# A change to a kernel

A Trainium2 kernel in Tile. Each change is traced through the code before it is run; then its result is given, and at the end why.

## The inputs

From the reference program:

~~~python
kernel_name = 'mk_xattn_ffn_d1_seqx_r2_228e2e'
~~~

The reference program's inputs, by name, type and shape:

~~~text
x: float32 [8, 1024, 1024]
ctx_2048: float32 [8, 64, 1024]
mask_BxS2_bk0: bool [8, 64]
L0_ffn_weight: float32 [1024, 1024]
L0_ffn_lora_A: float32 [8, 16, 1024]
L0_ffn_lora_B: float32 [8, 1024, 16]
L0_ffn_router_w: float32 [8, 1024]
~~~

## The kernel

This version passes the check below.

~~~python
import math
from contextlib import ExitStack
import concourse.bass as bass
import concourse.tile as tile
from concourse import mybir
from concourse.bass import ts
from concourse.masks import make_identity
from concourse._compat import with_exitstack
F32 = mybir.dt.float32
U32 = mybir.dt.uint32
U8 = mybir.dt.uint8
AF = mybir.ActivationFunctionType
ALU = mybir.AluOpType
AX = mybir.AxisListType
P = 128
EPS = 1e-5
NEG = 1e30
SCALING = 2.0
@with_exitstack
def kernel_body(
    ctx: ExitStack,
    tc: tile.TileContext,
    x: bass.AP,
    mem: bass.AP,
    mask: bass.AP,
    w_t: bass.AP,
    ar_t: bass.AP,
    lb: bass.AP,
    out: bass.AP,
):
    nc = tc.nc
    B, S, D = x.shape
    M = mem.shape[1]
    O = w_t.shape[1]
    ER = lb.shape[0]
    E = ar_t.shape[1] - ER
    R = ER // E
    KD = D // P
    HB = 512
    NH = O // HB
    NT = B * S // P
    TPB = S // P
    QD = D // 4
    NB = 32
    xf = x.rearrange("b s d -> (b s) d")
    of = out.rearrange("b s d -> (b s) d")
    memf = mem.rearrange("b m d -> (b m) d")
    NP = NT // 2
    NQ = NP // 2
    PPB = TPB // 2
    KH = KD // 2
    HK = KH // 2
    HH = HB // 2
    const = ctx.enter_context(tc.tile_pool(name="const", bufs=1))
    xpool = ctx.enter_context(tc.tile_pool(name="xpool", bufs=10))
    ring = ctx.enter_context(tc.tile_pool(name="ring", bufs=6))
    turned = ctx.enter_context(tc.tile_pool(name="turned", bufs=2))
    sums = ctx.enter_context(tc.tile_pool(name="sums", bufs=1))
    memp = ctx.enter_context(tc.tile_pool(name="memp", bufs=2))
    small = ctx.enter_context(tc.tile_pool(name="small", bufs=1))
    dram = ctx.enter_context(tc.tile_pool(name="dram", bufs=3, space=bass.MemoryType.DRAM))
    ps_at = ctx.enter_context(tc.tile_pool(name="ps_at", bufs=1, space=bass.MemoryType.PSUM))
    ps_rt = ctx.enter_context(tc.tile_pool(name="ps_rt", bufs=1, space=bass.MemoryType.PSUM))
    ps_pp = ctx.enter_context(tc.tile_pool(name="ps_pp", bufs=6, space=bass.MemoryType.PSUM))
    mm, tt = nc.tensor.matmul, nc.vector.tensor_tensor
    def bank_of(name: str):
        return ps_pp.tile([P, HB], F32, tag="pp", name=name)
    def load_blocked(dst, rows):
        v = rows.rearrange("(t i) d -> i t d", i=NB)
        for q in range(4):
            nc.sync.dma_start(
                out=dst[q * NB : (q + 1) * NB], in_=v[:, :, q * QD : (q + 1) * QD]
            )
    def transpose_blocked(dst, src):
        nc.vector.transpose(
            dst.rearrange("p k (t i) -> p t k i", i=NB),
            src.rearrange("p t (k i) -> p t k i", i=NB),
        )
    xts, xss, mems = {}, {}, {}
    def load_xs(u: int):
        xss[u] = []
        for r in range(2):
            xs = ring.tile([P, 4, QD], F32, tag="ring", name=f"xs_{u}_{r}")
            load_blocked(xs, xf[(2 * u + r) * P : (2 * u + r + 1) * P, :])
            xss[u].append(xs)
    def load_xt(u: int):
        xts[u] = []
        for r in range(2):
            xt = xpool.tile([P, D], F32, tag="xt", name=f"xt_{u}_{r}")
            nc.sync.dma_start(out=xt, in_=xf[(2 * u + r) * P : (2 * u + r + 1) * P, :])
            xts[u].append(xt)
    def load_mem(b: int, halves=(0, 1)):
        if b not in mems:
            mems[b] = memp.tile([2 * M, D], F32, tag="mem", name=f"mem_{b}")
        for h in halves:
            nc.sync.dma_start(out=mems[b][h * M : (h + 1) * M, :], in_=mem[b])
    art_sb = const.tile([P, KD, ER + E], F32, name="art_sb")
    art_v = ar_t.rearrange("(q k i) c -> q i k c", q=4, i=NB)
    wt_v = w_t.rearrange("(q k i) o -> q i k o", q=4, i=NB)
    blk = {}
    def load_w(kh: int, oh: int):
        w = const.tile([P, KH, HB], F32, name=f"w{kh + 1}{oh + 1}")
        for q in range(4):
            nc.sync.dma_start(
                out=w[q * NB : (q + 1) * NB, :, :],
                in_=wt_v[q][:, kh * KH : (kh + 1) * KH, ts(oh, HB)],
            )
        blk[kh + 1, oh + 1] = w
    load_xt(0)
    load_mem(0, (0,))
    mask_u8 = const.tile([P, B, M], U8, name="mask_u8")
    nc.sync.dma_start(
        out=mask_u8.rearrange("p b m -> p (b m)"),
        in_=mask.rearrange("b m -> (b m)").partition_broadcast(P),
    )
    load_mem(0, (1,))
    for q in range(4):
        nc.sync.dma_start(out=art_sb[q * NB : (q + 1) * NB, :, :], in_=art_v[q])
    load_xt(1)
    load_w(0, 0)
    load_w(1, 1)
    load_w(0, 1)
    lb_sb = const.tile([ER, O], F32, name="lb_sb")
    nc.sync.dma_start(out=lb_sb, in_=lb)
    load_w(1, 0)
    load_xs(2)
    load_xt(2)
    ident = const.tile([P, P], F32, name="ident")
    make_identity(nc, ident)
    eps_sb = const.tile([P, 2], F32, name="eps_sb")
    nc.gpsimd.memset(eps_sb[:, 0:1], EPS)
    nc.gpsimd.memset(eps_sb[:, 1:2], EPS * D)
    iota_e = const.tile([P, 2, E], F32, name="iota_e")
    for e in range(E):
        nc.gpsimd.memset(iota_e[:, :, e : e + 1], float(e))
    biases, valids = {}, {}
    def mask_bias(b: int):
        biases[b] = memp.tile([P, M], F32, tag="bias", name=f"bias_{b}")
        nc.vector.tensor_copy(biases[b], mask_u8[:, b, :])
        valids[b] = memp.tile([P, 1], F32, tag="valid", name=f"valid_{b}")
        nc.vector.tensor_reduce(valids[b], biases[b], AX.X, ALU.max)
        nc.vector.tensor_scalar(biases[b], biases[b], NEG, -NEG, ALU.mult, ALU.add)
    def keep_warm(count: int, src):
        idle = bank_of("idle")
        n = src.shape[-1]
        for _ in range(count):
            mm(idle[:, :n], ident, src, start=True, stop=True)
    def row_stats(mv, src, name: str, parts: int = P):
        st = small.tile([P, D // HB, 6], F32, tag="st", name=f"st_{name}")
        for c in range(D // HB):
            nc.vector.bn_stats(st[:parts, c, :], src[:, ts(c, HB)])
        nc.vector.bn_aggr(mv, st[:parts])
    sts, stds = {}, {}
    def x_sums(u: int):
        sm = small.tile([P, 2, 1], F32, tag="sm", name=f"sm_{u}")
        nm = small.tile([P, 2, 1], F32, tag="nm", name=f"nm_{u}")
        for r in range(2):
            nc.scalar.activation(
                nowhere, xts[u][r], AF.Identity, accum_out=sm[:, r, :]
            )
        nc.scalar.mul(nm, sm, -1.0 / D)
        stds[u] = nm
    def x_squares(u: int):
        ss = small.tile([P, 2, 1], F32, tag="ss", name=f"ss_{u}")
        for r in range(2):
            nc.scalar.activation(
                nowhere, xts[u][r], AF.Square, bias=stds[u][:, r, :],
                accum_out=ss[:, r, :],
            )
        stds[u] = ss
    def x_root(u: int):
        ss = stds[u]
        stds[u] = small.tile([P, 2, 1], F32, tag="std_att", name=f"std_att{u}")
        nc.scalar.activation(stds[u], ss, AF.Sqrt, bias=eps_sb[:, 1:2])
    def x_stats(u: int):
        x_sums(u)
        x_squares(u)
        x_root(u)
    xmv = {}
    def x_stats_vector(u: int, r: int):
        if r == 0:
            xmv[u] = small.tile([P, 2, 2], F32, tag="mv_att", name=f"mv_att{u}", bufs=2)
        row_stats(xmv[u][:, r, :], xts[u][r], f"att{u}_{r}")
    def x_std(u: int):
        mv = xmv.pop(u)
        stds[u] = small.tile([P, 2, 1], F32, tag="std_att", name=f"std_att{u}")
        nc.scalar.activation(
            stds[u], mv[:, :, 1:2], AF.Sqrt, bias=eps_sb[:, 1:2], scale=float(D)
        )
    junk = const.tile([P, D], mybir.dt.bfloat16, name="junk")
    nowhere = junk
    fts = {}
    def f_sums(u: int):
        sm = small.tile([P, 2, 1], F32, tag="smf", name=f"smf_{u}")
        nm = small.tile([P, 2, 1], F32, tag="nmf", name=f"nmf_{u}")
        for r in range(2):
            nc.scalar.activation(
                nowhere, xts[u][r], AF.Identity, accum_out=sm[:, r, :]
            )
        nc.scalar.mul(nm, sm, -1.0 / D)
        fts[u] = nm
    def f_squares(u: int):
        nm = fts[u]
        ss = small.tile([P, 2, 1], F32, tag="ssf", name=f"ssf_{u}")
        for r in range(2):
            nc.scalar.activation(
                nowhere, xts[u][r], AF.Square, bias=nm[:, r, :], accum_out=ss[:, r, :]
            )
        fts[u] = nm, ss
    def f_std(u: int):
        nm, ss = fts[u]
        std = small.tile([P, 2, 1], F32, tag="stdf", name=f"stdf_{u}")
        nc.scalar.activation(std, ss, AF.Sqrt, bias=eps_sb[:, 0:1], scale=1.0 / D)
        fts[u] = nm, std
    def f_rows(u: int):
        nm, std = fts.pop(u)
        rstd = small.tile([P, 2, 1], F32, tag="rstdf", name=f"rstdf_{u}")
        nc.vector.reciprocal(rstd, std)
        nmr = small.tile([P, 2, 1], F32, tag="nmrf", name=f"nmrf_{u}")
        tt(nmr, nm, rstd, ALU.mult)
        for r in range(2):
            h = ring.tile([P, D], F32, tag="ring", name=f"h_{u}_{r}")
            hss.setdefault(u, []).append(h)
            nc.scalar.activation(
                h, xts[u][r], AF.Identity, bias=nmr[:, r, :], scale=rstd[:, r, :]
            )
        norm_send(u)
    def blocked(src):
        return src.rearrange("p (q k i) -> p k q i", q=4, i=NB)
    mcs, mem_ts = {}, {}
    def centre_mem(b: int, chunks: bool):
        m = mems[b]
        if (b, "mv") not in mcs:
            mv = small.tile([P, 2], F32, tag="mv_mem", name=f"mv_mem_{b}", bufs=2)
            row_stats(mv[:M], m[:M], f"mem_{b}", M)
            mcs[b, "mv"] = mv
        mc = ring.tile([P, D], F32, tag="ring", name=f"memc_{b}_{chunks}")
        nc.vector.tensor_scalar(
            mc[:M].rearrange("p (k q i) -> p k q i", q=4, i=NB) if chunks else mc[:M],
            blocked(m[:M]) if chunks else m[:M],
            mcs[b, "mv"][:M, 0:1],
            None,
            ALU.subtract,
        )
        return mc
    def void_mem(b: int):
        nc.scalar.activation(mems[b], mems[b], AF.Identity, scale=valids[b])
    def turn_mem_pe(b: int, chunks: bool):
        mc = centre_mem(b, chunks)
        mt = memp.tile([P, KD, M], F32, tag="memT", name=f"memT_{b}_{chunks}", bufs=1)
        tr = ps_at.tile([P, KD, M], F32, tag="at", name=f"trm_{b}_{chunks}")
        for k in range(KD):
            nc.tensor.transpose(tr[:, k, :], mc[:M, ts(k, P)], ident[:M, :M])
        nc.scalar.copy(mt, tr)
        mem_ts[b, chunks] = mt
    def send_mem(b: int):
        mc = centre_mem(b, False)
        mcs[b] = dram.tile([M, D], F32, tag="md", name=f"md_{b}", bufs=2)
        nc.sync.dma_start(out=mcs[b], in_=mc[:M])
        void_mem(b)
        msr = ring.tile([P, D], F32, tag="ring", name=f"ms_{b}")
        ms = msr[:, : M // NB * QD].rearrange("p (t c) -> p t c", c=QD)
        load_blocked(ms, mcs[b])
        mcs[b, "ms"] = ms
    def turn_mem(b: int):
        mt = memp.tile([P, KD, M], F32, tag="memT", name=f"memT_{b}_True", bufs=1)
        transpose_blocked(mt, mcs[b, "ms"])
        mem_ts[b, True] = mt
    x_ts, scs, ps, pts, ros, hds, hss = {}, {}, {}, {}, {}, {}, {}
    def transpose_pe(parts, src, name: str):
        for c in range(2):
            v = bank_of(f"tr_{name}_{c}").rearrange("p (k i) -> p k i", i=P)
            for k in range(KH):
                nc.tensor.transpose(v[:, k, :], src[:, ts(c * KH + k, P)], ident)
            nc.scalar.copy(parts[c], v)
    def xT_tile(u: int, r: int):
        t = ring.tile([P, KD, P], F32, tag="ring", name=f"xT_{u}_{r}")
        x_ts.setdefault(u, []).append(t)
        return t
    def att_turn_pe(u: int, r: int):
        t = xT_tile(u, r)
        transpose_pe((t[:, :KH, :], t[:, KH:, :]), xts[u][r], f"x{u}_{r}")
    def att_turn(u: int):
        for r in range(2):
            transpose_blocked(xT_tile(u, r), xss[u][r])
    def att_scores(u: int):
        mt = mem_ts[u // PPB, u > 1]
        sct = ps_at.tile([2 * M, P], F32, tag="at", name=f"sct_{u}")
        for k in range(KD):
            for r in range(2):
                mm(
                    sct[r * M : (r + 1) * M, :], mt[:, k, :], x_ts[u][r][:, k, :],
                    start=(k == 0), stop=(k == KD - 1),
                )
        scs[u] = small.tile([2 * M, P], F32, tag="tp", name=f"scts_{u}", bufs=2)
        nc.scalar.copy(scs[u], sct)
    def att_rstd(u: int):
        sts[u] = small.tile([P, 2, 1], F32, tag="rstd_att", name=f"rstd_att{u}")
        nc.vector.reciprocal(sts[u], stds.pop(u))
    def att_sc(u: int):
        sc = ps_at.tile([P, 2, M], F32, tag="at", name=f"sc_{u}")
        nc.tensor.transpose(sc.rearrange("p j m -> p (j m)"), scs.pop(u), ident)
        scs[u] = sc
    def att_exp(u: int):
        b, rstd, sc = u // PPB, sts.pop(u), scs.pop(u)
        s = small.tile([P, 2, M], F32, tag="s", name=f"s_{u}")
        for r in range(2):
            nc.vector.scalar_tensor_tensor(
                s[:, r, :], sc[:, r, :], rstd[:, r, :], biases[b], ALU.mult, ALU.add
            )
        mx = small.tile([P, 2], F32, tag="mx", name=f"mx_{u}")
        nc.vector.tensor_reduce(mx, s, AX.X, ALU.max, negate=True)
        den = small.tile([P, 2], F32, tag="den", name=f"den_{u}")
        for r in range(2):
            nc.scalar.activation(
                s[:, r, :], s[:, r, :], AF.Exp, bias=mx[:, r : r + 1],
                accum_out=den[:, r : r + 1],
            )
        ps[u] = s, den
    def att_divide(u: int):
        s, den = ps[u]
        rden = small.tile([P, 2], F32, tag="rden", name=f"rden_{u}")
        nc.vector.reciprocal(rden, den)
        tt(s, s, rden.unsqueeze(2).to_broadcast([P, 2, M]), ALU.mult)
        ps[u] = s
    def att_turn_p(u: int):
        ptp = ps_at.tile([2 * M, P], F32, tag="at", name=f"ptp_{u}")
        nc.tensor.transpose(ptp, ps.pop(u).rearrange("p j m -> p (j m)"), ident)
        pts[u] = small.tile([2 * M, P], F32, tag="tp", name=f"pt_{u}", bufs=2)
        nc.scalar.copy(pts[u], ptp)
    def att_readout(u: int):
        m = mems[u // PPB]
        for c in range(NH):
            for r in range(2):
                ro = bank_of(f"ro_{u}_{c}_{r}")
                rows = slice(r * M, (r + 1) * M)
                mm(ro, pts[u][rows, :], m[rows, ts(c, HB)], start=True, stop=True)
                ros[u, c, r] = ro
    def att_add_tile(u: int, r: int):
        for c in range(NH):
            add(u, ros.pop((u, c, r)), r, c)
    def att_add(u: int):
        for r in range(2):
            att_add_tile(u, r)
    nst = {}
    def norm_stats(u: int, r: int, at_once: bool = True):
        mv = small.tile([P, 2], F32, tag=f"mv_ffn{r}", name=f"mv_ffn{u}_{r}")
        row_stats(mv, xts[u][r], f"ffn{u}_{r}")
        nst[u, r] = mv
        if at_once:
            norm_std(u, r)
    def norm_std(u: int, r: int):
        mv = nst[u, r]
        std = small.tile([P, 1], F32, tag=f"std_ffn{r}", name=f"std_ffn{u}_{r}")
        nc.scalar.activation(std, mv[:, 1:2], AF.Sqrt, bias=eps_sb[:, 0:1])
        nst[u, r] = mv, std
    def norm_rows(u: int, r: int, here: bool):
        mv, std = nst.pop((u, r))
        rstd = small.tile([P, 1], F32, tag=f"rstd_ffn{r}", name=f"rstd_ffn{u}_{r}")
        nc.vector.reciprocal(rstd, std)
        h = ring.tile([P, D], F32, tag="ring", name=f"h_{u}_{r}")
        hss.setdefault(u, []).append(h)
        if here:
            nc.vector.tensor_scalar(
                h.rearrange("p (k q i) -> p k q i", q=4, i=NB), blocked(xts[u][r]),
                mv[:, 0:1], rstd, ALU.subtract, ALU.mult,
            )
            return
        nmr = small.tile([P, 1], F32, tag=f"nmr{r}", name=f"nmr{u}_{r}")
        nc.vector.scalar_tensor_tensor(nmr, mv[:, 0:1], -1.0, rstd, ALU.mult, ALU.mult)
        nc.scalar.activation(h, xts[u][r], AF.Identity, bias=nmr, scale=rstd)
    def norm_send(u: int):
        hds[u] = dram.tile([2 * P, D], F32, tag="hd", name=f"hd_{u}")
        hs_in, hss[u] = hss[u], []
        for r in range(2):
            nc.sync.dma_start(out=hds[u][r * P : (r + 1) * P, :], in_=hs_in[r])
        for r in range(2):
            hs = ring.tile([P, 4, QD], F32, tag="ring", name=f"hs_{u}_{r}")
            load_blocked(hs, hds[u][r * P : (r + 1) * P, :])
            hss[u].append(hs)
    has, hbs, pas, axls, axwts, sms = {}, {}, {}, {}, {}, {}
    def h_tiles(u: int):
        has[u] = turned.tile([P, 2, KH, P], F32, tag="hA", name=f"hA_{u}")
        hbs[u] = turned.tile([P, 2, KH, P], F32, tag="hB", name=f"hB_{u}", bufs=3)
    def rt_turn_pe(u: int, r: int):
        if r == 0:
            h_tiles(u)
        transpose_pe((has[u][:, r], hbs[u][:, r]), hss[u][r], f"h{u}_{r}")
    def rt_turn_tile(u: int, r: int):
        if r == 0:
            h_tiles(u)
        half = KH * NB
        for t, c in ((has[u], 0), (hbs[u], half)):
            transpose_blocked(t[:, r], hss[u][r][:, :, c : c + half])
    def rt_turn(u: int):
        for r in range(2):
            rt_turn_tile(u, r)
    def rt_low_rank(u: int):
        for r in range(2):
            rt_low_rank_tile(u, r)
    def rt_low_rank_tile(u: int, r: int):
        if r == 0:
            pas[u] = ps_rt.tile([P, 2, ER + E], F32, tag="rt", name=f"pa_{u}")
        pa = pas[u]
        for k in range(KD):
            h = (has[u] if k < KH else hbs[u])[:, r, k % KH, :]
            mm(pa[:, r, :], h, art_sb[:, k, :], start=(k == 0), stop=(k == KD - 1))
        if r == 1:
            axls[u] = small.tile([P, 2, ER + E], F32, tag="axl", name=f"axl_{u}", bufs=1)
            nc.scalar.copy(axls[u], pas.pop(u))
    def rt_top(u: int):
        axl = axls[u]
        top = small.tile([P, 2, 8], F32, tag="top", name=f"top_{u}")
        idx = small.tile([P, 2, 8], U32, tag="idx", name=f"idx_{u}")
        for r in range(2):
            nc.vector.max(top[:, r, :], axl[:, r, ER : ER + E])
        dl = small.tile([P, 2, 1], F32, tag="dl", name=f"dl_{u}")
        tt(dl, top[:, :, 1:2], top[:, :, 0:1], ALU.subtract)
        e2 = small.tile([P, 2, 1], F32, tag="e2", name=f"e2_{u}")
        nc.scalar.activation(e2, dl, AF.Exp)
        for r in range(2):
            nc.vector.max_index(idx[:, r, :], top[:, r, :], axl[:, r, ER : ER + E])
        idf = small.tile([P, 2, 2], F32, tag="idf", name=f"idf_{u}")
        nc.vector.tensor_copy(idf, idx[:, :, 0:2])
        we = small.tile([P, 2, E], F32, tag="we", name=f"we_{u}")
        we2 = small.tile([P, 2, E], F32, tag="we2", name=f"we2_{u}")
        for t, i in ((we, 0), (we2, 1)):
            tt(t, iota_e, idf[:, :, i : i + 1].to_broadcast([P, 2, E]), ALU.is_equal)
        w1 = small.tile([P, 2, 1], F32, tag="w1", name=f"w1_{u}")
        nc.vector.tensor_scalar(w1, e2, 1.0, None, ALU.add)
        nc.vector.reciprocal(w1, w1)
        w2 = small.tile([P, 2, 1], F32, tag="w2", name=f"w2_{u}")
        tt(w2, w1, e2, ALU.mult)
        for t, w in ((we, w1), (we2, w2)):
            tt(t, t, w.to_broadcast([P, 2, E]), ALU.mult)
        tt(we, we, we2, ALU.add)
        for r in range(2):
            ax_e = axl[:, r, :ER].rearrange("p (e r) -> p e r", r=R)
            tt(ax_e, ax_e, we[:, r, :].unsqueeze(2).to_broadcast([P, E, R]), ALU.mult)
    def rt_turn_low_rank(u: int):
        axl = axls.pop(u)
        trw = ps_rt.tile([ER, 2, P], F32, tag="rt", name=f"trw_{u}")
        for r in range(2):
            nc.tensor.transpose(trw[:, r, :], axl[:, r, :ER], ident)
        axwts[u] = small.tile([ER, 2, P], F32, tag="axwt", name=f"axwt_{u}", bufs=2)
        nc.scalar.copy(axwts[u], trw)
    def block_sums(outs, a11, a12, a21, a22):
        s1, s2, s3, s4 = outs
        def one():
            tt(s1, a21, a22, ALU.add)
            tt(s2, s1, a11, ALU.subtract)
        def two():
            tt(s4, a12, s2, ALU.subtract)
            tt(s3, a11, a21, ALU.subtract)
        return one, two
    def rt_sums(u: int):
        sms[u] = sums.tile([P, 2, KH, P], F32, tag="s14", name=f"s14_{u}", bufs=2)
        s2, s3 = [
            sums.tile([P, 2, HK, P], F32, tag=f"s{i}", name=f"s{i}_{u}").rearrange(
                "p h k i -> p (h k) i"
            )
            for i in (2, 3)
        ]
        outs = sss[u] = sms[u][:, 0], s2, s3, sms[u][:, 1]
        ha, hb = has[u], hbs[u]
        for do in block_sums(outs, ha[:, 0], hb[:, 0], ha[:, 1], hb[:, 1]):
            do()
    sss = {}
    w11, w21, w22, w12 = blk[1, 1], blk[2, 1], blk[2, 2], blk[1, 2]
    t2, t3, t4 = [const.tile([P, KH, HB], F32, name=f"t{i}") for i in (2, 3, 4)]
    t1 = w12
    def weight_sums(*todo):
        for k in range(KH):
            for o, x1, x2, op in todo:
                tt(o[:, k, :], x1[:, k, :], x2[:, k, :], op)
    quarters = {}
    def quarter(w, i: int, j: int):
        return w[:, i * HK : (i + 1) * HK, j * HH : (j + 1) * HH]
    def quarter_sums(name: str, w):
        b11, b12, b21, b22 = [quarter(w, i, j) for i in (0, 1) for j in (0, 1)]
        q2, q3, q4 = [
            const.tile([P, HK, HH], F32, name=f"{name}_{i}") for i in (2, 3, 4)
        ]
        tt(q3, b22, b12, ALU.subtract)
        tt(q2, q3, b11, ALU.add)
        tt(b12, b12, b11, ALU.subtract)
        tt(q4, b21, q2, ALU.subtract)
        quarters[name] = b11, b21, b22, b12, q2, q3, q4
    def add(u: int, bank, r: int, c: int):
        xc = xts[u][r][:, ts(c, HB)]
        tt(xc, bank, xc, ALU.add)
    def lora(u: int, bank, r: int, c0: int, n: int):
        mm(bank, axwts[u][:, r, :], lb_sb[:, c0 : c0 + n], start=False, stop=True,
           skip_group_check=True)
    def block(bank, a, w, start: bool, between=None, after: int = 0):
        n = a.shape[1]
        if between and not isinstance(between, dict):
            between = {after: between}
        for k in range(n):
            mm(bank, a[:, k, :], w[:, k, :], start=(start and k == 0), stop=(k == n - 1),
               skip_group_check=True)
            if between and k in between:
                between[k]()
    pps = {}
    def product(u: int, i: int, between=None, after: int = 0):
        if i == 1:
            pps[u] = bank_of(f"b5_{u}") if u < 2 else None, bank_of(f"ch_{u}")
        b5, chain = pps[u]
        if i == 1:
            block(chain, has[u][:, 0], w11, True, between, after)
        elif i == 5:
            block(b5, sms[u][:, 0], t1, True, between, after)
        elif i == 6:
            block(chain, sss[u][1], t2, False, between, after)
        elif i == 7:
            block(chain, sss[u][2], t3, False, between, after)
        else:
            lora(u, chain, 1, HB, HB)
    def product_add(u: int, i: int):
        b5, chain = pps[u]
        if i == 5:
            add(u, b5, 1, 1)
            add(u, b5, 0, 1)
        else:
            add(u, chain, *{1: (0, 0), 6: (0, 1), 7: (1, 0), 8: (1, 1)}[i])
    L2 = {2: (0, 0), 3: (0, 1), 4: (1, 0), 5: (None, 1)}
    def joint_plain(i: int, p: int, between=None, after: int = 0):
        r, c = L2[i]
        bank = bank_of(f"j{i}_{p}")
        a, w = {
            2: (hbs[p][:, 0], w21), 3: (sms[p][:, 1], w22), 4: (hbs[p][:, 1], t4)
        }[i]
        block(bank, a, w, True, between, after)
        lora(p, bank, r, c * HB, HB)
        return lambda: add(p, bank, r, c)
    jss = {}
    def joint_sums(i: int, u: int):
        tags = "s2", "s3", "q3", "q4"
        outs = [
            sums.tile([P, 2, HK, P], F32, tag=t, name=f"{t}_j{i}_{u}") for t in tags
        ]
        of_pair = sms if i == 5 else hbs
        up, lo = of_pair[u], of_pair[u + 1]
        for r, j in ((0, 5), (1, 3)) if i == 5 else ((0, 2), (1, 4)):
            jss[j] = [o[:, r] for o in outs]
        return block_sums(
            outs, up[:, :, :HK], up[:, :, HK:], lo[:, :, :HK], lo[:, :, HK:]
        )
    def joint(i: int, u: int, hooks):
        v = u + 1
        r, c = L2[i]
        a, d = [
            {2: hbs[p][:, 0], 3: sms[p][:, 1], 4: hbs[p][:, 1], 5: sms[p][:, 0]}[i]
            for p in (u, v)
        ]
        s1, s2, s3, s4 = jss.pop(i)
        name = {2: "w21", 3: "w22", 4: "t4", 5: "t1"}[i]
        b11, b21, b22, q1, q2, q3, q4 = quarters[name]
        lower, upper = bank_of(f"jl{i}_{u}"), bank_of(f"ju{i}_{u}")
        p2, p5, p4, chain = [b[:, k * HH : (k + 1) * HH] for b in (upper, lower) for k in (0, 1)]
        def to_x(p, src, first: int, n: int):
            cols = slice(c * HB + first, c * HB + first + n)
            for row in (0, 1) if r is None else (r,):
                xc = xts[p][row][:, cols]
                tt(xc, src, xc, ALU.add)
        def part(p, k: int, src):
            to_x(p, src, k * HH, HH)
        def low(p, bank, k: int):
            if r is not None:
                lora(p, bank, r, c * HB + k * HH, HH)
        def hook(step: int):
            for do in hooks.get(step, ()):
                do()
        block(p4, d[:, HK:], q4, True)
        low(v, p4, 0)
        hook(1)
        block(chain, a[:, :HK], b11, True)
        part(u, 0, chain)
        hook(2)
        block(p2, a[:, HK:], b21, True)
        low(u, p2, 0)
        hook(3)
        block(p5, s1, q1, True)
        part(v, 1, p5)
        hook(4)
        block(chain, s2, q2, False)
        part(u, 1, chain)
        hook(5)
        block(p5, s4, b22, False)
        low(u, p5, 1)
        hook(6)
        block(chain, s3, q3, False)
        part(v, 0, chain)
        to_x(u, upper, 0, HB)
        hook(7)
        def end():
            low(v, chain, 1)
            to_x(v, lower, 0, HB)
        return end
    def store(u: int, r: int, cols=slice(0, D)):
        nc.sync.dma_start(
            out=of[(2 * u + r) * P : (2 * u + r + 1) * P, cols], in_=xts[u][r][:, cols]
        )
    def start():
        keep_warm(8, ident)
        for r in range(2):
            x_stats_vector(0, r)
            att_turn_pe(0, r)
        keep_warm(5, ident)
        turn_mem_pe(0, False)
        mask_bias(0)
        x_std(0)
        void_mem(0)
        keep_warm(2, ident)
        att_rstd(0)
        att_scores(0)
        att_sc(0)
        att_exp(0)
        x_stats_vector(1, 0)
        att_turn_pe(1, 0)
        att_divide(0)
        att_turn_p(0)
        att_readout(0)
        x_stats_vector(1, 1)
        x_std(1)
        att_turn_pe(1, 1)
        att_add_tile(0, 0)
        norm_stats(0, 0)
        att_add_tile(0, 1)
        norm_rows(0, 0, True)
        norm_stats(0, 1)
        att_scores(1)
        keep_warm(2, w11[:, 0, :])
        rt_turn_pe(0, 0)
        norm_rows(0, 1, True)
        att_rstd(1)
        att_sc(1)
        att_exp(1)
        product(0, 1)
        rt_turn_pe(0, 1)
        att_divide(1)
        att_turn_p(1)
        rt_low_rank(0)
        nc.scalar.mul(lb_sb, lb_sb, SCALING)
        product_add(0, 1)
        rt_sums(0)
        att_readout(1)
        weight_sums((t3, w22, w12, ALU.subtract), (t2, t3, w11, ALU.add))
        product(0, 6)
        rt_top(0)
        product_add(0, 6)
        rt_turn_low_rank(0)
        weight_sums((t1, w12, w11, ALU.subtract))
        product(0, 7)
        att_add_tile(1, 0)
        product_add(0, 7)
        norm_stats(1, 0)
        att_add_tile(1, 1)
        norm_rows(1, 0, True)
        norm_stats(1, 1)
        product(0, 5)
        product(0, 8)
        product_add(0, 5)
        norm_rows(1, 1, True)
        rt_turn_pe(1, 0)
        turn_mem_pe(0, True)
        product(1, 1)
        product_add(0, 8)
        rt_turn_pe(1, 1)
        x_stats(2)
        att_turn(2)
        product_add(1, 1)
        rt_low_rank(1)
        rt_sums(1)
        att_scores(2)
        load_xs(3)
        load_xt(3)
        load_mem(1)
        product(1, 6, lambda: att_sc(2))
        att_rstd(2)
        att_exp(2)
        att_turn(3)
        rt_top(1)
        product_add(1, 6)
        att_divide(2)
        product(1, 5, lambda: att_turn_p(2), 2)
        rt_turn_low_rank(1)
        weight_sums((t4, w21, t2, ALU.subtract))
        product_add(1, 5)
        product(1, 7)
        product_add(1, 7)
        att_readout(2)
        product(1, 8)
        att_add(2)
        product_add(1, 8)
    def norm(u: int):
        for r in range(2):
            norm_rows(u, r, False)
        norm_send(u)
    def first_joint():
        end = joint_plain(3, 0)
        x_stats(3)
        for r in range(2):
            norm_stats(2, r)
        norm(2)
        end()
        att_scores(3)
        end = joint_plain(3, 1, lambda: att_sc(3))
        att_rstd(3)
        att_exp(3)
        end()
        att_divide(3)
        load_xs(4)
        load_xt(4)
        end = joint_plain(2, 0, lambda: att_turn_p(3), 1)
        mask_bias(1)
        send_mem(1)
        end()
        att_readout(3)
        end = joint_plain(2, 1)
        att_add(3)
        rt_turn(2)
        end()
        for r in range(2):
            norm_stats(3, r)
        norm(3)
        store(0, 0)
        store(1, 0)
        load_xt(5)
        x_stats(4)
        quarter_sums("w22", w22)
        end = joint_plain(4, 0)
        turn_mem(1)
        att_turn(4)
        load_xs(5)
        end()
        rt_sums(2)
        end = joint_plain(4, 1)
        quarter_sums("t1", t1)
        att_scores(4)
        def last():
            end()
            for p in (0, 1):
                store(p, 1)
            att_rstd(4)
            att_exp(4)
        pending.append(last)
    pending = []
    def quad(u: int):
        v, n, m, f = [u + i for i in range(1, 5)]
        more = n < NP
        far = f < NP
        b = f // PPB
        new_mem = far and f % PPB == 0
        product(u, 1, (lambda: att_sc(n)) if u == 2 else None, 1)
        pending.pop()()
        product_add(u, 1)
        if new_mem:
            load_mem(b)
        if more:
            x_stats(m)
        rt_low_rank_tile(u, 0)
        rt_turn(v)
        product(u, 6)
        if more:
            att_turn(m)
        if u == 2:
            att_divide(n)
            att_turn_p(n)
        product_add(u, 6)
        if far:
            load_xs(f)
            load_xt(f)
        rt_low_rank_tile(u, 1)
        product(u, 7)
        rt_top(u)
        if new_mem:
            mask_bias(b)
            send_mem(b)
        product_add(u, 7)
        if more:
            att_readout(n)
            att_scores(m)
            rt_turn_low_rank(u)
            att_add(n)
        if more:
            product(v, 1, {0: lambda: att_sc(m), 2: lambda: product(u, 8)})
            att_rstd(m)
            att_exp(m)
            rt_sums(v)
            product_add(u, 8)
            product_add(v, 1)
            f_sums(n)
            att_divide(m)
            rt_low_rank_tile(v, 0)
            product(v, 6, lambda: att_turn_p(m), 1)
            f_squares(n)
        else:
            rt_sums(v)
            product(v, 1, {0: lambda: rt_turn_low_rank(u), 2: lambda: product(u, 8)})
            product_add(u, 8)
            product_add(v, 1)
            rt_low_rank_tile(v, 0)
            product(v, 6)
        if far:
            att_turn(f)
        product_add(v, 6)
        rt_low_rank_tile(v, 1)
        product(v, 7)
        if new_mem:
            turn_mem(b)
        rt_top(v)
        if more:
            f_std(n)
            f_rows(n)
        product_add(v, 7)
        one, two = joint_sums(5, u)
        one()
        if more:
            att_readout(m)
        if far:
            att_scores(f)
        if u == 2:
            quarter_sums("w21", w21)
        if more:
            rt_turn_low_rank(v)
            att_add(m)
        two()
        def low_v():
            product(v, 8)
            product_add(v, 8)
        if more:
            hooks = {2: [low_v]}
        else:
            hooks = {1: [lambda: rt_turn_low_rank(v)], 3: [low_v]}
        if far:
            x_sums(f)
            x_squares(f)
            x_root(f)
            hooks[3] = [lambda: att_sc(f)]
        end_5 = joint(5, u, hooks)
        hooks = {1: [end_5]}
        if more:
            f_sums(m)
            hooks[5] = [lambda: rt_turn(n)]
        if far:
            hooks[2] = [lambda: att_rstd(f), lambda: att_exp(f)]
            hooks[7] = [lambda: att_divide(f)]
        end_3 = joint(3, u, hooks)
        if m + 2 < NP:
            load_xs(m + 2)
        one, two = joint_sums(2, u)
        one()
        hooks = {1: [end_3], 2: [two]}
        if more:
            f_squares(m)
            f_std(m)
            hooks[5] = [lambda: f_rows(m)]
        if far:
            hooks[3] = [lambda: att_turn_p(f)]
        if u == 2:
            hooks[7] = [lambda: quarter_sums("t4", t4)]
        end_2 = joint(2, u, hooks)
        def rows_0():
            end_2()
            for p in (u, v):
                store(p, 0)
            if m + 2 < NP:
                load_xt(m + 2)
        hooks = {1: [rows_0]}
        if more:
            hooks[5] = [lambda: rt_sums(n)]
        end_4 = joint(4, u, hooks)
        def last():
            end_4()
            for p in (u, v):
                store(p, 1)
        pending.append(last)
    engines = mybir.EngineType
    with tc.manual_schedule(engines={engines.PE, engines.DVE, engines.Activation, engines.SP}):
        start()
        first_joint()
        for q in range(1, NQ):
            quad(2 * q)
        pending.pop()()
_OUT_SHAPE = (8, 1024, 1024)
def kernel(**inputs):
    import numpy as _np
    import concourse.bacc as _bacc
    import concourse.tile as _tile
    from concourse import mybir as _mybir
    from concourse.bass_utils import run_bass_kernel_spmd as _run
    lora_a = _np.asarray(inputs["L0_ffn_lora_A"])
    lora_b = _np.asarray(inputs["L0_ffn_lora_B"])
    n_e, n_r, d_in = lora_a.shape
    router = _np.asarray(inputs["L0_ffn_router_w"])
    laid_out = {
        "x": _np.asarray(inputs["x"]),
        "ctx": _np.asarray(inputs["ctx_2048"]),
        "mask": _np.asarray(inputs["mask_BxS2_bk0"]),
        "w_t": _np.asarray(inputs["L0_ffn_weight"]).T,
        "ar_t": _np.concatenate([lora_a.reshape(n_e * n_r, d_in), router], axis=0).T,
        "lb": lora_b.transpose(0, 2, 1).reshape(n_e * n_r, lora_b.shape[1]),
    }
    nc = _bacc.Bacc("TRN2", target_bir_lowering=False, num_devices=1)
    arrays, args = {}, []
    for name, a in laid_out.items():
        a = _np.ascontiguousarray(a)
        arrays[f"in_{name}_dram"] = a
        args.append(
            nc.dram_tensor(
                f"in_{name}_dram", a.shape, _mybir.dt.from_np(a.dtype), kind="ExternalInput"
            ).ap()
        )
    args.append(
        nc.dram_tensor("out_0_dram", _OUT_SHAPE, _mybir.dt.float32, kind="ExternalOutput").ap()
    )
    with _tile.TileContext(nc) as tc:
        kernel_body(tc, *args)
    r = _run(nc, [arrays], core_ids=[0])
    return r.results[0]["out_0_dram"]
~~~

## The check

Each version is built for the chip and then run in the instruction-level simulator with its race detector on. The run must end, and the outputs must be finite and agree with the reference within bounds. A version can fail by a data race, a semaphore race, a deadlock, NaN or inf, wrong values, a read of memory that it has not written, or a refusal by the build. The simulator fills memory that was never written with NaN and refuses most reads of bytes that still belong to an earlier tile. Tile gives a tile its slot at its first write; tiles of one tag take their slots in the order in which the code first writes them, while other ready work may be reordered; a deadlock over slots is found when the kernel is built.

## Change 1, to the kernel above

~~~diff
--- before.py
+++ after.py
@@ -114,17 +114,17 @@
         in_=mask.rearrange("b m -> (b m)").partition_broadcast(P),
     )
     load_mem(0, (1,))
+    load_xt(1)
+    load_w(0, 0)
+    load_w(1, 0)
     for q in range(4):
         nc.sync.dma_start(out=art_sb[q * NB : (q + 1) * NB, :, :], in_=art_v[q])
-    load_xt(1)
-    load_w(0, 0)
+    load_xs(2)
+    load_xt(2)
+    load_w(0, 1)
     load_w(1, 1)
-    load_w(0, 1)
     lb_sb = const.tile([ER, O], F32, name="lb_sb")
     nc.sync.dma_start(out=lb_sb, in_=lb)
-    load_w(1, 0)
-    load_xs(2)
-    load_xt(2)
     ident = const.tile([P, P], F32, name="ident")
     make_identity(nc, ident)
     eps_sb = const.tile([P, 2], F32, name="eps_sb")
@@ -267,19 +267,23 @@
         transpose_blocked(mt, mcs[b, "ms"])
         mem_ts[b, True] = mt
     x_ts, scs, ps, pts, ros, hds, hss = {}, {}, {}, {}, {}, {}, {}
-    def transpose_pe(parts, src, name: str):
+    def transpose_pe(parts, src, name: str, later: bool = False):
+        copies = []
         for c in range(2):
             v = bank_of(f"tr_{name}_{c}").rearrange("p (k i) -> p k i", i=P)
             for k in range(KH):
                 nc.tensor.transpose(v[:, k, :], src[:, ts(c * KH + k, P)], ident)
-            nc.scalar.copy(parts[c], v)
+            copies.append(lambda c=c, v=v: nc.scalar.copy(parts[c], v))
+            if not later:
+                copies.pop()()
+        return copies
     def xT_tile(u: int, r: int):
         t = ring.tile([P, KD, P], F32, tag="ring", name=f"xT_{u}_{r}")
         x_ts.setdefault(u, []).append(t)
         return t
-    def att_turn_pe(u: int, r: int):
+    def att_turn_pe(u: int, r: int, later: bool = False):
         t = xT_tile(u, r)
-        transpose_pe((t[:, :KH, :], t[:, KH:, :]), xts[u][r], f"x{u}_{r}")
+        return transpose_pe((t[:, :KH, :], t[:, KH:, :]), xts[u][r], f"x{u}_{r}", later)
     def att_turn(u: int):
         for r in range(2):
             transpose_blocked(xT_tile(u, r), xss[u][r])
@@ -601,7 +605,23 @@
         nc.sync.dma_start(
             out=of[(2 * u + r) * P : (2 * u + r + 1) * P, cols], in_=xts[u][r][:, cols]
         )
-    def start():
+    def x_std_tile(u: int, r: int):
+        if r == 0:
+            stds[u] = small.tile([P, 2, 1], F32, tag="std_att", name=f"std_att{u}")
+        nc.scalar.activation(
+            stds[u][:, r, :], xmv[u][:, r, 1:2], AF.Sqrt, bias=eps_sb[:, 1:2],
+            scale=float(D),
+        )
+    def add_and_stats(u: int, r: int):
+        st = small.tile([P, D // HB, 6], F32, tag="st", name=f"st_ffn{u}_{r}")
+        for c in range(NH):
+            add(u, ros.pop((u, c, r)), r, c)
+            nc.vector.bn_stats(st[:, c, :], xts[u][r][:, ts(c, HB)])
+        mv = small.tile([P, 2], F32, tag=f"mv_ffn{r}", name=f"mv_ffn{u}_{r}")
+        nc.vector.bn_aggr(mv, st)
+        nst[u, r] = mv
+        norm_std(u, r)
+    def first():
         keep_warm(8, ident)
         for r in range(2):
             x_stats_vector(0, r)
@@ -609,139 +629,152 @@
         keep_warm(5, ident)
         turn_mem_pe(0, False)
         mask_bias(0)
+        nc.vector.tensor_scalar(mems[0], mems[0], valids[0], None, ALU.mult)
         x_std(0)
-        void_mem(0)
         keep_warm(2, ident)
         att_rstd(0)
         att_scores(0)
         att_sc(0)
         att_exp(0)
-        x_stats_vector(1, 0)
-        att_turn_pe(1, 0)
+        copies = att_turn_pe(1, 0, True)
+        keep_warm(5, ident)
         att_divide(0)
         att_turn_p(0)
         att_readout(0)
+        x_stats_vector(1, 0)
+        x_std_tile(1, 0)
+        for do in copies:
+            do()
+        att_turn_pe(1, 1)
+        add_and_stats(0, 0)
+        keep_warm(10, ident)
+        add(0, ros.pop((0, 0, 1)), 1, 0)
+        norm_rows(0, 0, True)
+        rt_turn_pe(0, 0)
+        add(0, ros.pop((0, 1, 1)), 1, 1)
+        norm_stats(0, 1)
+        norm_rows(0, 1, True)
         x_stats_vector(1, 1)
-        x_std(1)
-        att_turn_pe(1, 1)
-        att_add_tile(0, 0)
-        norm_stats(0, 0)
-        att_add_tile(0, 1)
-        norm_rows(0, 0, True)
-        norm_stats(0, 1)
+        x_std_tile(1, 1)
+        banks = {}
+        def plain(r: int, c: int, k: int, between=None):
+            if k == 0:
+                banks[r, c] = bank_of(f"plain_{r}_{c}")
+            block(
+                banks[r, c], (has, hbs)[k][0][:, r], blk[k + 1, c + 1], k == 0, between
+            )
+        def finish(r: int, c: int):
+            lora(0, banks[r, c], r, c * HB, HB)
+        def plain_add(r: int, c: int):
+            add(0, banks[r, c], r, c)
+        plain(0, 0, 0)
         att_scores(1)
-        keep_warm(2, w11[:, 0, :])
-        rt_turn_pe(0, 0)
-        norm_rows(0, 1, True)
+        rt_turn_pe(0, 1)
         att_rstd(1)
-        att_sc(1)
+        plain(0, 0, 1, {0: lambda: att_sc(1)})
         att_exp(1)
-        product(0, 1)
-        rt_turn_pe(0, 1)
-        att_divide(1)
-        att_turn_p(1)
-        rt_low_rank(0)
-        nc.scalar.mul(lb_sb, lb_sb, SCALING)
-        product_add(0, 1)
-        rt_sums(0)
-        att_readout(1)
-        weight_sums((t3, w22, w12, ALU.subtract), (t2, t3, w11, ALU.add))
-        product(0, 6)
-        rt_top(0)
-        product_add(0, 6)
-        rt_turn_low_rank(0)
-        weight_sums((t1, w12, w11, ALU.subtract))
-        product(0, 7)
-        att_add_tile(1, 0)
-        product_add(0, 7)
-        norm_stats(1, 0)
-        att_add_tile(1, 1)
-        norm_rows(1, 0, True)
-        norm_stats(1, 1)
-        product(0, 5)
-        product(0, 8)
-        product_add(0, 5)
-        norm_rows(1, 1, True)
-        rt_turn_pe(1, 0)
-        turn_mem_pe(0, True)
-        product(1, 1)
-        product_add(0, 8)
-        rt_turn_pe(1, 1)
-        x_stats(2)
         att_turn(2)
-        product_add(1, 1)
-        rt_low_rank(1)
-        rt_sums(1)
-        att_scores(2)
         load_xs(3)
         load_xt(3)
         load_mem(1)
-        product(1, 6, lambda: att_sc(2))
+        att_divide(1)
+        rt_low_rank_tile(0, 0)
+        att_turn_p(1)
+        nc.scalar.mul(lb_sb, lb_sb, SCALING)
+        x_sums(2)
+        rt_low_rank_tile(0, 1)
+        turn_mem_pe(0, True)
+        plain(1, 0, 0)
+        rt_top(0)
+        x_squares(2)
+        x_root(2)
+        att_readout(1)
+        plain(1, 0, 1)
+        att_add(1)
+        for r in range(2):
+            norm_stats(1, r)
+            norm_rows(1, r, True)
+        att_scores(2)
+        rt_turn_low_rank(0)
+        def finish_left():
+            finish(0, 0)
+            finish(1, 0)
+        plain(0, 1, 0, {1: lambda: att_sc(2), 3: finish_left})
         att_rstd(2)
         att_exp(2)
+        for r in range(2):
+            plain_add(r, 0)
+        plain(0, 1, 1)
+        att_divide(2)
+        weight_sums((t3, w22, w12, ALU.subtract), (t2, t3, w11, ALU.add))
+        for r in range(2):
+            rt_turn_pe(1, r)
+        finish(0, 1)
+        plain_add(0, 1)
+        x_stats(3)
+        store(0, 0)
+        plain(1, 1, 0, {1: lambda: att_turn_p(2)})
+        rt_sums(1)
+        att_readout(2)
+        plain(1, 1, 1)
+        att_add(2)
         att_turn(3)
+        finish(1, 1)
+        weight_sums((t1, w12, w11, ALU.subtract))
+        plain_add(1, 1)
+        store(0, 1)
+        f_sums(2)
+        f_squares(2)
+        f_std(2)
+        load_xs(4)
+        load_xt(4)
+        product(1, 1)
+        product_add(1, 1)
+        f_rows(2)
+        att_scores(3)
+        rt_low_rank_tile(1, 0)
+        att_sc(3)
+        att_rstd(3)
+        att_exp(3)
+        rt_low_rank_tile(1, 1)
+        product(1, 6)
+        att_divide(3)
+        product_add(1, 6)
         rt_top(1)
-        product_add(1, 6)
-        att_divide(2)
-        product(1, 5, lambda: att_turn_p(2), 2)
-        rt_turn_low_rank(1)
+        product(1, 5, lambda: att_turn_p(3), 1)
+        product_add(1, 5)
         weight_sums((t4, w21, t2, ALU.subtract))
-        product_add(1, 5)
+        mask_bias(1)
+        send_mem(1)
         product(1, 7)
         product_add(1, 7)
-        att_readout(2)
-        product(1, 8)
-        att_add(2)
+        x_stats(4)
+        att_readout(3)
+        rt_turn_low_rank(1)
+        load_xt(5)
+        att_turn(4)
+        att_add(3)
+        end = joint_plain(3, 1, {0: lambda: product(1, 8)})
         product_add(1, 8)
-    def norm(u: int):
-        for r in range(2):
-            norm_rows(u, r, False)
-        norm_send(u)
-    def first_joint():
-        end = joint_plain(3, 0)
-        x_stats(3)
-        for r in range(2):
-            norm_stats(2, r)
-        norm(2)
+        f_sums(3)
+        f_squares(3)
+        f_std(3)
+        quarter_sums("w22", w22)
         end()
-        att_scores(3)
-        end = joint_plain(3, 1, lambda: att_sc(3))
-        att_rstd(3)
-        att_exp(3)
+        end = joint_plain(2, 1)
+        rt_turn(2)
+        turn_mem(1)
         end()
-        att_divide(3)
-        load_xs(4)
-        load_xt(4)
-        end = joint_plain(2, 0, lambda: att_turn_p(3), 1)
-        mask_bias(1)
-        send_mem(1)
-        end()
-        att_readout(3)
-        end = joint_plain(2, 1)
-        att_add(3)
-        rt_turn(2)
-        end()
-        for r in range(2):
-            norm_stats(3, r)
-        norm(3)
-        store(0, 0)
         store(1, 0)
-        load_xt(5)
-        x_stats(4)
-        quarter_sums("w22", w22)
-        end = joint_plain(4, 0)
-        turn_mem(1)
-        att_turn(4)
-        load_xs(5)
-        end()
+        f_rows(3)
         rt_sums(2)
         end = joint_plain(4, 1)
         quarter_sums("t1", t1)
+        load_xs(5)
         att_scores(4)
         def last():
             end()
-            for p in (0, 1):
-                store(p, 1)
+            store(1, 1)
             att_rstd(4)
             att_exp(4)
         pending.append(last)
@@ -878,8 +911,7 @@
         pending.append(last)
     engines = mybir.EngineType
     with tc.manual_schedule(engines={engines.PE, engines.DVE, engines.Activation, engines.SP}):
-        start()
-        first_joint()
+        first()
         for q in range(1, NQ):
             quad(2 * q)
         pending.pop()()
~~~

### Trace

1. Hunks in order.
 - Load order: `load_xt(1)`, w11, w21, router weights, `load_xs(2)`, `load_xt(2)`, w12, w22, lb. Tags ring and xt; SP queue.
 - `transpose_pe` gains `later`, which returns its ACT copies unissued; pp banks and ring tile xT_1_0.
 - New `x_std_tile` and `add_and_stats`; tags std_att, st, mv_ffn0, std_ffn0.
 - `start` and `first_joint` become `first`: voiding of mem 0 moves to DVE, pair 0 becomes a plain product (`plain`, `finish`, `plain_add`), pair 1 keeps products 1, 6, 5, 7, 8 plus `joint_plain` 3, 2, 4. Tags pp, at, rt, ring, xt, tp, s, memT, hA, hB, s14.
 - The call site runs `first()` only.

2. Sizes: 64 row tiles, NP=32, NQ=16, KD=8, KH=4, PPB=4, and 2M=128. PE, DVE, ACT and SP run in written order, so no slot wait may depend on something later in the text on its own engine.

3. Ring, 6 slots, by first write. xs_2 takes 2, xT_0 takes 2, memc_0_False takes 1, giving 5. Does the deferred xT_1_0 break the order? Its copies run at `for do in copies`, before `att_turn_pe(1, 1)` writes xT_1_1, and xT_0 was freed by `att_scores(0)`. Live then: xs_2 and xT_1, 4 in all. h_0_0 and h_0_1 make 6 at most.

4. Ring continued. `att_scores(1)` frees xT_1, `rt_turn_pe(0, 1)` frees h_0_1, and `att_turn(2)` adds 2 and frees xs_2. With xs_3, live is 4; memc_0_True makes 5 and goes after its transposes. h_1 brings 6. `att_scores(2)` frees xT_2, `rt_turn_pe(1, r)` frees h_1, and `att_turn(3)` trades xs_3 for xT_3. xs_4 makes 4, h_2 makes 6. `norm_send(2)` then needs hs_2_0: its slot comes from h_2_0 once the DMA to hd, issued earlier on SP, is done.

5. Tightest ring point: after `att_scores(3)` frees xT_3, live is xs_4 (2), hs_2 (2), memc_1, ms_1, which is 6. `att_turn(4)` wants two. xT_4_0 takes memc_1's slot after the md DMA, which SP has before the ms load; xT_4_1 takes xs_4_0's slot, read by the transpose just before. Then `rt_turn(2)` frees hs_2, `turn_mem(1)` frees ms_1, h_3/hs_3 enter, and `load_xs(5)` follows with xT_4 and hs_3 live: 6. No wait points forward.

6. xt, 10 slots: pairs 0 to 4 fill them. `load_xt(5)` needs both tiles of pair 0. `store(0, 0)` and `store(0, 1)` precede it on SP, and nothing touches pair 0 afterwards, since `last` stores only `store(1, 1)`. In `quad(2)`, `load_xt(6)` needs pair 1: `store(1, 0)` is in `first`, and `pending.pop()()` issues `store(1, 1)` before. Closed.

7. pp, 6 banks. At `att_readout(0)` the two deferred tr_x1_0 banks are held, plus four ro banks: 6, provided idle is gone. idle is written only by earlier PE matmuls and has no reader. Next, `att_turn_pe(1, 1)` needs two banks. The ACT copies releasing tr_x1_0 stand ahead; before them ACT has `x_std_tile(1, 0)`, which waits only on DVE stats of xts[1], and those follow `att_divide(0)`. Nothing there waits on the new transposes, so no cycle.

8. Later pp counts: plain_0_0 and plain_1_0 plus four ro_1 make 6 at `att_readout(1)`; `att_add(1)` drains four. plain_0_1 then makes 3, and `plain_add(r, 0)` releases two. plain_1_1 plus four ro_2 is 5, since plain_0_1 is read by `plain_add(0, 1)` earlier on DVE. ch_1 plus four ro_3 is 5, and j3_1 is the sixth.

9. at (1 bank): trm, sct_0, sc_0, ptp_0, sct_1, sc_1, ptp_1, trm True, sct_2, sc_2, ptp_2, sct_3, sc_3, ptp_3, sct_4. Each reader (ACT copy or `att_exp`) stands before the next writer. rt: pa_0, trw_0, pa_1, trw_1 likewise. tp with 2 buffers: pt_1 dies at `att_readout(1)`, ahead of `att_scores(2)`.

10. Single-buffered small tiles. std_att1 is written after `att_rstd(0)`; `x_root(2)` follows `att_rstd(1)`; `x_stats(3)` follows `att_rstd(2)`; `x_stats(4)` follows `att_rstd(3)`. s_2 follows `att_turn_p(1)`, s_3 follows `att_turn_p(2)`. nmf_3 from `f_sums(3)` follows `f_rows(2)`. axl_1 follows `rt_turn_low_rank(0)`. memT_0_True follows `att_scores(1)`, and `turn_mem(1)` follows `att_scores(3)`.

11. Are both halves of stds[1] written before `att_rstd(1)`? `x_std_tile(1, 0)` and `x_std_tile(1, 1)` write columns r=0 and r=1 from xmv[1], both before. The x rows of pair 1 are still raw then; `att_add(1)` comes later. `x_sums(2)`/`x_squares(2)` precede `att_add(2)`, and `x_stats(3)` precedes `att_add(3)`.

12. Index check: `ros[u, c, r]` is stored by (u, c, r). `add(0, ros.pop((0, 0, 1)), 1, 0)` takes c=0, r=1; `ros.pop((0, 1, 1))` goes to r=1, c=1. `add_and_stats(0, 0)` takes r=0 for c=0 and 1, with stats on each updated half. Each bank is consumed once.

13. Plain product: `plain(r, c, 0)` uses has[0][:, r] with blk[1, c+1], start True; `plain(r, c, 1)` uses hbs and blk[2, c+1], start False. As the Trainium skill's PSUM page states, a matmul without the first flag adds where the bit is set; each bank holds one group, so no other group's clear interferes. Lora closes each: `finish_left` at step 3 of plain(0,1,0) follows `rt_turn_low_rank(0)`, and lb_sb was scaled once, earlier.

14. Is w12 spoiled early? t1 overwrites w12 in `weight_sums((t1, ...))`. Its plain readers, plain(0,1,0) and plain(1,1,0), precede it in text, so Tile orders the write after them. t3 and t2 read w12 unaltered before. t4 uses w21 and t2, both intact. `quarter_sums("w22", w22)` comes after joint_plain(3, 1) issues its matmuls; `quarter_sums("t1", t1)` comes after product(1,5).

15. Pair 1 completeness: chain adds go to (0,0), (0,1), (1,0), (1,1) after 1, 6, 7, 8; b5 to (1,1) and (0,1); j3, j2, j4 to (0,1), (0,0), (1,0) with lora. `store(1, 0)` follows the j2 add, `store(1, 1)` the j4 add. Product 8 in the hook has axwts[1] ready, and it runs in another bank.

16. DVE voiding: `tensor_scalar(mems[0], mems[0], valids[0], None, ALU.mult)` has identical in and out patterns, an fp32 [P,1] scalar, and follows `mask_bias(0)`. It is after the first centring read and before `att_readout(0)`. Exact overlap lets no element be replaced before its own read; the VectorE page's warning concerns partial overlap.

17. hA (2): hA_2 from `rt_turn(2)` follows every hA_0 reader. s14: s14_1 and s14_2 fit, and s14_3 waits for joint_plain(3,1), long issued. Handover to `quad(2)`: hs_3, xs_5, sct_4, sms[2], and quarters w22 and t1 all exist. `norm` is gone and has no caller left.

18. Weighing: no fault found. The riskiest new access is the deferred copy of the two tr_x1_0 banks across `att_readout(0)`, with all six banks held; it closes at `for do in copies: do()`, placed before `att_turn_pe(1, 1)`. The forecast is a pass, with a slot cycle missed in the ring count as the main residual risk.

Verdict before the run: it passes the check (chance of passing: 88 in 100).

### Result

The version passed the check. It also gave the right result on a Trainium2 chip.

## Why change 1 passed

A near version deadlocked:

~~~text
DeadlockException: Deadlock detected!
Tile memc_0_False_236 (needed by I-237, InstTensorScalarPtr from kernel.py::241) is waiting for a slot of tag 'ring' of pool 'ring' (bufs=6); all of that tag's slots are held by xT_0_0_195, xT_0_1_212, xs_2_0_115, xs_2_1_120, xs_3_0_141, xs_3_1_146.
If the tiles on a line above must be live at the same time, raise bufs= for their tag or give some of them another tag.
  line 950, in kernel: with _tile.TileContext(nc) as tc:
~~~

From that version to this one:

~~~diff
--- before.py
+++ after.py
@@ -126,7 +126,4 @@
     lb_sb = const.tile([ER, O], F32, name="lb_sb")
     nc.sync.dma_start(out=lb_sb, in_=lb)
-    load_xs(3)
-    load_xt(3)
-    load_mem(1)
     ident = const.tile([P, P], F32, name="ident")
     make_identity(nc, ident)
@@ -678,4 +675,7 @@
         att_exp(1)
         att_turn(2)
+        load_xs(3)
+        load_xt(3)
+        load_mem(1)
         att_divide(1)
         rt_low_rank_tile(0, 0)
~~~

The place that could most easily have broken is the six-slot `ring`. Before `memc_0_False` is first written, `load_xs(2)` holds two slots and the two xT_0 tiles two more; `memc_0_False` makes five. The xT_0 tiles cannot go earlier: `att_scores(0)` reads them together with `mem_ts`, and `turn_mem_pe(0, False)` makes that from `memc_0_False`.

The near version issued `load_xs(3)` among the opening loads. Its message lists exactly the result: xT_0_0, xT_0_1, xs_2_0, xs_2_1, xs_3_0 and xs_3_1 hold all six slots, while `memc_0_False` waits. xT_0 waits for its reader `att_scores(0)`, which waits for `memc_0_False`; xs_2 goes only at `att_turn(2)` and xs_3 at `att_turn(3)`, both later in DVE order. That is a cycle.

Here `load_xs(3)` stands after `att_turn(2)`. By then `att_scores(1)` and `rt_turn_pe(0, 1)` have freed xT_1 and h_0, and `att_turn(2)` has freed xs_2, so xT_2 and xs_3 make four. The deciding rule is the stated Tile slot rule, with the code's `bufs=6` and the message. The pass was also seen on a chip; the near version gave no program.

The trace in hindsight. Steps 3 and 4 decided it: five live slots at `memc_0_False`, and four once xs_3 arrives after `att_turn(2)`. Both recount correctly, and step 3's xT_0 and xs_2 are among the near version's holders.

Step 14 is false in a detail: "t3 and t2 read w12 unaltered" – `(t2, t3, w11, ALU.add)` reads t3 and w11; only t3 reads w12. The ordering conclusion stands.

Step 18 named the six-bank `pp` moment as riskiest and left the ring as residual doubt; the near run shows the ring was the sharper edge. The pass settles the residual doubt on slot cycles for this version.

To carry over. When prefetch loads move in a hand-ordered Tile kernel, count the live tiles of their tag at each first write up to the load's consumer, and where they fill all slots, check that at least one holder does not wait for a reader that depends on the tile still waiting for a slot.
